# A change to a kernel

A Trainium2 kernel in raw Bass. Each change is traced through the code before it is run; then its result is given, and at the end why.

## The inputs

From the reference program:

~~~python
kernel_name = 'mk_adaln_ffn_d1_seqx_r8_8c658a'
~~~

The reference program's inputs, by name, type and shape:

~~~text
x: float32 [8, 128, 512]
condB_coeff: float32 [8]
mask_Bx4096x4096_ik1: int32 [8, 512, 512]
L0_cond_W: float32 [512, 512]
L0_cond_b: float32 [512]
L0_ffn_gate_w: float32 [16, 512]
L0_ffn_bias: float32 [16]
L0_ffn_Wg: float32 [16, 256, 512]
L0_ffn_Wu: float32 [16, 256, 512]
L0_ffn_Wd: float32 [16, 512, 256]
L0_ffn_Sg: float32 [256, 512]
L0_ffn_Su: float32 [256, 512]
L0_ffn_Sd: float32 [512, 256]
~~~

## The kernel

This version passes the check below. Parts that the changes do not touch are left out, as marked.

~~~python
from contextlib import ExitStack
import concourse.bass as bass
from concourse import mybir
F32 = mybir.dt.float32
F32R = mybir.dt.float32r
BF16 = mybir.dt.bfloat16
I32 = mybir.dt.int32
U32 = mybir.dt.uint32
ALU = mybir.AluOpType
ACT = mybir.ActivationFunctionType
AX_X = mybir.AxisListType.X
P = 128
LOG_P = 7
TOPK = 4
WORD_BITS = 24
AHEAD = 3
PAIR = 2
MARK = 64
def const_layout(E, n_slots):
    return {
        "ident": P, "before": P, "ones": P, "column": P, "slot": n_slots, "power": n_slots,
        "expert": E, "upto": E * E, "below": E * E, "run": E + 2, "token1": 1, "trash": 1,
    }
def adaln_ffn(nc, xT, x, coeff, mask, WT, bias_cond, gateT, bias_gate, WguT, WdT, SguT, SdT, consts, out):
    n_tiles = xT.shape[0]
    H = x.shape[2]
    KH = H // P
    E = gateT.shape[2]
    KI = WdT.shape[2]
    I = KI * P
    NT = n_tiles * P
    ROW = H + E
    MIN_SLOTS = TOPK * n_tiles
    MAX_SLOTS = MIN_SLOTS + E - 1
    NS = 2 * WORD_BITS
    assert MAX_SLOTS <= NS
    SH = n_tiles
    with ExitStack() as ctx:
        def sb(name, shape, dt=F32):
            return ctx.enter_context(nc.sbuf_tensor(name, shape, dt))
        def bank(name):
            return ctx.enter_context(nc.psum_tensor(name, [P, 512], F32))
        def sem(name):
            return ctx.enter_context(nc.semaphore(name))
        h_rows = nc.dram_tensor("h_rows", [NT, ROW], F32, kind="Internal").ap()
        raw_gu = [sb(f"raw_gu{i}", [P, KH, 2 * I]) for i in range(2)]
        raw_d = [sb(f"raw_d{i}", [P, KI, H]) for i in range(2)]
        gu_hi = sb("gu_hi", [P, 2, KH, 2 * I], F32R)
        gu_lo = sb("gu_lo", [P, 2, KH, 2 * I], F32R)
# ... lines 50 to 69 left out
        const, at = {}, 0
# ... lines 71 to 76 left out
        slot_b = sb("slot_b", [P, NS, E], BF16)
# ... lines 78 to 84 left out
        idxf = sb("idxf", [P, PAIR, 8])
        hot = sb("hot", [P, PAIR, E, TOPK])
        wsum = sb("wsum", [P, n_tiles])
        winv = sb("winv", [P, n_tiles])
        cw = sb("cw", [P, n_tiles, E])
        sel = sb("sel", [P, n_tiles, E], F32R)
        sel_all = sb("sel_all", [P, E], F32R)
        pos_i = sb("pos_i", [P, n_tiles * E], I32)
        sl_i = sb("sl_i", [P, n_tiles * E], I32)
        col_b = sb("col_b", [P, E, n_tiles], BF16)
        sl_f = sb("sl_f", [P, n_tiles, E])
        sl_b = sb("sl_b", [P, n_tiles, E], BF16)
        nt_i = sb("nt_i", [P, E], I32)
        nt_f = sb("nt_f", [P, E])
        end_f = sb("end_f", [P, E])
        base_f = sb("base_f", [P, E])
        active = sb("active", [P, E])
        active_e = sb("active_e", [P, E])
        rank = sb("rank", [P, E])
        last_run = sb("last_run", [P, 1])
        run_f = sb("run_f", [P, NS])
        run_i = sb("run_i", [1, NS], I32)
        run_odd = sb("run_odd", [1, NS], I32)
        first = sb("first", [P, NS])
        first_i = sb("first_i", [1, NS], I32)
        runs_f = sb("runs_f", [P, E + 2])
        runs_i = sb("runs_i", [1, E + 2], I32)
        words_f = sb("words_f", [P, 8])
        words = sb("words", [1, 8], I32)
        AV = sb("AV", [P, n_tiles, 2, NS, E], BF16)
        found = sb("found", [P, NS])
        pad = sb("pad", [P, NS])
        take_i = sb("take_i", [P, NS], U32)
        give_i = sb("give_i", [P, NS], U32)
        cw_row = sb("cw_row", [P, E])
        cw_col = sb("cw_col", [P, MAX_SLOTS])
        scratch = raw_mask[:].rearrange("p a b -> p (a b)")
        def part(start, *shape):
            n = 1
            for d in shape:
                n *= d
            v = scratch[:, start:start + n].bitcast(F32)
            return v.rearrange("p (a b) -> p a b", a=shape[0])
        ended = part(0, NS, E)
        ended_a = part(NS * E, NS, E)
        begun = part(2 * NS * E, NS, E)
        tri = part(3 * NS * E, E, E)
        at_run = part(3 * NS * E, E + 2, E)
        at = 3 * NS * E + (E + 2) * E
        B = [scratch[:, at + i * NT // 2:at + (i + 1) * NT // 2].bitcast(BF16).rearrange("p (c t) -> p c t", t=n_tiles)
             for i in range(2)]
        at += NT
        hot_e = scratch[:, at:at + NS * E // 2].bitcast(BF16).rearrange("p (s e) -> p s e", e=E)
        flags = part(at + NS * E // 2, 2, NS)
        ps_a = [bank(f"ps_a{i}") for i in range(2)]
        ps_b = [bank(f"ps_b{i}") for i in range(2)]
        ps_t = [bank(f"ps_t{i}") for i in range(2)]
        ps_z = bank("ps_z")
        ps_g = bank("ps_g")
        ps_gate = [ps_g, ps_z]
        PIECES = [slice(0, KH // 2), slice(KH // 2, KH)]
        (s_small, s_whi, s_wlo, s_xhi, s_xlo, s_sign, s_cond, s_h, s_hT, s_hThi, s_hTlo,
         s_gate, s_gwhi, s_gwlo, s_sig, s_cw, s_cwst, s_sel, s_pos, s_words, s_dve, s_B, s_list, s_idx,
         s_up, s_silu, s_zmul, s_zT, s_zhi, s_zlo, s_down, s_ysh, s_yex, s_trash,
         s_guhi, s_gulo, s_dhi, s_dlo, s_xgT, s_xghi, s_xglo, s_cwsel, s_scat, s_done, s_bias, s_eq, s_av, s_avp,
         s_ranked, s_hot) = [
            sem(n) for n in (
                "small whi wlo xhi xlo sign cond h hT hThi hTlo gate gwhi gwlo sig cw cwst sel pos "
                "words dve B list idx up silu zmul zT zhi zlo down ysh yex trash guhi gulo dhi dlo xgT xghi xglo "
                "cwsel scat done bias eq av avp ranked hot").split()]
        s_w = [sem(f"w{i}") for i in range(len(PIECES))]
        s_sw = [sem(f"sw{i}") for i in range(len(PIECES) + 1)]
        s_xT = [sem(f"xT{i}") for i in range(2)]
        s_hst = [sem(f"hst{i}") for i in range(2)]
        s_mask = [sem(f"mask{i}") for i in range(2)]
        s_xnat = [sem(f"xnat{i}") for i in range(2)]
        s_yst = [sem(f"yst{i}") for i in range(2)]
        s_rawgu = [sem(f"rawgu{i}") for i in range(2)]
        s_rawd = [sem(f"rawd{i}") for i in range(2)]
        s_gath = [sem(f"gath{i}") for i in range(AHEAD)]
        N_SMALL = 3
        N_SPLIT = 5
        SPLIT_SHARED = [3, 5, 7]
        SPLIT_AT = SH - 2
        ACT_AV, POOL_AV = range(0, n_tiles // 2), range(n_tiles // 2, n_tiles)
        lists_after = {3: range(0, 3), 4: range(3, 7), 5: range(7, 12), 6: range(12, E)}
        def slots(eng, inner, last):
            eng.wait_ge(s_words, 1)
            count = eng.value_load(words[0:1, 0:1], min_val=MIN_SLOTS, max_val=MAX_SLOTS)
            def step(s):
                if s + 1 < MIN_SLOTS:
                    inner(s)
                    step(s + 1)
                elif s + 1 == MAX_SLOTS:
                    last(s)
                else:
                    with eng.If(count > s + 1):
                        inner(s)
                        step(s + 1)
                    with eng.Else():
                        last(s)
            step(0)
        def flag_words(eng, kind):
            return [eng.value_load(words[0:1, 1 + 2 * kind + i:2 + 2 * kind + i], min_val=0, max_val=(1 << WORD_BITS) - 1)
                    for i in range(2)]
        def flag(pair, s):
            return (pair[s // WORD_BITS] >> (s % WORD_BITS)) & 1
        class Next:
            def __init__(self, eng):
                self.eng = eng
                eng.wait_ge(s_words, 1)
                self.word = flag_words(eng, 0)
                self.at = {}
            def look(self, s):
                run = self.eng.value_load(run_i[0:1, s:s + 1], min_val=0, max_val=E - 1)
                self.at[s] = (self.eng.snap(flag(self.word, s)), self.eng.snap(run & 1), run)
            def loads(self, s):
                return (((self.at[s][2] + 1) >> 1) + 1) * 16
            def branch(self, s, split, keep):
                is_next, odd, _ = self.at[s]
                with self.eng.If(is_next > 0):
                    with self.eng.If(odd > 0):
                        split(0)
                    with self.eng.Else():
                        split(1)
                with self.eng.Else():
                    keep()
            def split(self, s, done, counted, n, split):
                def keep():
                    self.eng.wait_ge(done, counted)
                    self.eng.sem_inc(done, n)
                self.branch(s, split, keep)
        block = ctx.enter_context(nc.Block())
        @block.sync
        def _(sp):
            def tile_in(t):
                if t >= 2:
                    sp.wait_ge(s_xhi, t - 1)
                    sp.wait_ge(s_xlo, t - 1)
                    sp.wait_ge(s_sign, t - 1)
                sp.dma_start(raw_xT[t % 2][:], xT[t]).then_inc(s_xT[t % 2], 16)
                sp.dma_start(raw_mask[:, t % 2, :], mask[t].rearrange("p k n -> p (k n)")).then_inc(s_mask[t % 2], 16)
            sp.dma_start(raw_xT[0][:], xT[0]).then_inc(s_xT[0], 16)
            for p, done in zip(PIECES, s_w):
                sp.dma_start(raw_gu[0][:, p], WT[:, p]).then_inc(done, 16)
            sp.dma_start(raw_mask[:, 0, :], mask[0].rearrange("p k n -> p (k n)")).then_inc(s_mask[0], 16)
            sp.dma_start(b_cond[:], bias_cond).then_inc(s_bias, 16)
            sp.dma_start(c_col[:], coeff).then_inc(s_bias, 16)
            tile_in(1)
            for dst, src in ((raw_gate[:], gateT), (b_gate[:], bias_gate), (k_all[:], consts)):
                sp.dma_start(dst, src).then_inc(s_small, 16)
            for t in range(n_tiles):
                if t + 2 < n_tiles:
                    tile_in(t + 2)
                if t in (1, 2):
                    p = PIECES[t - 1]
                    sp.dma_start(raw_gu[1][:, p], SguT[:, p]).then_inc(s_sw[t - 1], 16)
                if t == 3:
                    sp.dma_start(raw_d[1][:], SdT).then_inc(s_sw[2], 16)
# ... lines 244 to 246 left out
            sp.dma_start(h_rows.rearrange("(t p) c -> p t c", p=P)[:, :, H:ROW], cw[:]).then_inc(s_cwst, 16)
            def load(e1, i, raw, weights, done):
                sp.dma_start(raw[i][:], weights[bass.ds(e1 - 1, 1), :, :, :].rearrange("e p k n -> (e p) k n"))\
                    .then_inc(done[i], 16)
            def run_in(e1, i):
                load(e1, i, raw_gu, WguT, s_rawgu)
                load(e1, i, raw_d, WdT, s_rawd)
            def residual_in(m):
                sp.dma_start(x_nat[m % 2], x[m]).then_inc(s_xnat[m % 2], 16)
            def rows_out(m):
                sp.wait_ge(s_ysh, m + 1)
                sp.dma_start(out[m * P:(m + 1) * P, :], y[m % 2][:]).then_inc(s_yst[m % 2], 16)
                if m + 2 < SH:
                    residual_in(m + 2)
# ... lines 261 to 265 left out
            for m in range(3):
                rows_out(m)
            sp.wait_ge(s_words, 1)
            sp.wait_ge(s_whi, N_SPLIT)
            sp.wait_ge(s_wlo, N_SPLIT)
            for r in range(2):
                run_in(sp.value_load(runs_i[0:1, r:r + 1], min_val=1, max_val=E), r)
            for m in range(3, SH - 1):
                rows_out(m)
            def next_but_one(s, i, e1):
                sp.wait_ge(s_guhi, 2 * (s + 1))
                sp.wait_ge(s_gulo, 2 * (s + 1))
                load(e1, i, raw_gu, WguT, s_rawgu)
                sp.wait_ge(s_dhi, s + 1)
                sp.wait_ge(s_dlo, s + 1)
                load(e1, i, raw_d, WdT, s_rawd)
            def slot(s):
                with sp.If(sp.value_load(first_i[0:1, s:s + 1], min_val=0, max_val=1) > 0):
                    run = sp.value_load(run_i[0:1, s:s + 1], min_val=0, max_val=E - 1)
                    e1 = sp.value_load(runs_i[0:1, bass.ds(run + 2, 1)], min_val=0, max_val=E)
                    with sp.If(e1 > 0):
                        known = sp.value_load(runs_i[0:1, bass.ds(run + 2, 1)], min_val=1, max_val=E)
                        with sp.If((run & 1) > 0):
                            next_but_one(s, 1, known)
                        with sp.Else():
                            next_but_one(s, 0, known)
            def inner(s):
                slot(s)
                if s == 0:
                    rows_out(SH - 1)
            slots(sp, inner, lambda s: None)
            sp.wait_ge(s_done, 1)
        def gather(pool, s):
            if s >= AHEAD:
                pool.wait_ge(s_xgT, s - AHEAD + 1)
                pool.wait_ge(s_cwsel, s - AHEAD + 1)
            pool.indirect_dma_start(xg[s % AHEAD][:], None, h_rows, bass.IndirectOffsetOnAxis(ap=take_i[:, s:s + 1], axis=0))\
                .then_inc(s_gath[s % AHEAD], 16)
        @block.gpsimd
        def _(pool):
            for t in range(n_tiles):
                pool.wait_ge(s_mask[t % 2], 16 * (t // 2 + 1))
                if t >= 2:
                    pool.wait_ge(s_cond, t - 1)
                pool.tensor_scalar(sign[t % 2][:], raw_mask[:, t % 2, :], 2, -1, ALU.mult, ALU.add).then_inc(s_sign, 1)
            def experts_of_slots():
                pool.wait_ge(s_ranked, 2)
                pool.tensor_tensor(hot_e, begun, ended, ALU.subtract).then_inc(s_hot, 1)
            pool.wait_ge(s_small, 16 * N_SMALL)
            for t in POOL_AV:
                pool.wait_ge(s_eq, t + 1)
                pool.tensor_scalar(AV[:, t, 0], AV[:, t, 1], const["token1"], None, ALU.mult).then_inc(s_avp, 1)
            experts_of_slots()
            pool.wait_ge(s_idx, 2)
            for q in s_hst:
                pool.wait_ge(q, 16 * (n_tiles // 2))
            pool.wait_ge(s_cwst, 16)
            for s in range(AHEAD):
                gather(pool, s)
            pool.wait_ge(s_dhi, 1)
            pool.tensor_tensor(d_lo[:, 0], raw_d[0][:], d_hi[:, 0], ALU.subtract).then_inc(s_dlo, 1)
            def scatter(s):
                pool.wait_ge(s_yex, s + 1)
                if s == 0:
                    pool.wait_ge(s_trash, 16)
                    for i in range(2):
                        pool.wait_ge(s_yst[i], 16 * (SH // 2))
                if s:
                    pool.wait_ge(s_scat, 16 * s)
                pool.indirect_dma_start(out, bass.IndirectOffsetOnAxis(ap=give_i[:, s:s + 1], axis=0), y[s % 2][:], None,
                                        compute_op=ALU.add).then_inc(s_scat, 16)
            after = Next(pool)
            def d_low(s):
                after.split(s - 1, s_dlo, s, 1, lambda i: halves(pool, i, s))
            def halves(eng, i, s):
                eng.wait_ge(s_dhi, s + 1)
                eng.tensor_tensor(d_lo[:, i], raw_d[i][:], d_hi[:, i], ALU.subtract).then_inc(s_dlo, 1)
            def inner(s):
                if AHEAD <= s + 2 < MAX_SLOTS:
                    gather(pool, s + 2)
                if s:
                    d_low(s)
                after.look(s)
                if s >= 2:
                    scatter(s - 2)
            def last(s):
                d_low(s)
                scatter(s - 2)
                scatter(s - 1)
                scatter(s)
                if s + 1 < MAX_SLOTS:
                    pool.wait_ge(s_gath[(s + 1) % AHEAD], 16 * ((s + 1) // AHEAD + 1))
                pool.wait_ge(s_scat, 16 * (s + 1))
                pool.sem_inc(s_done, 1)
            slots(pool, inner, last)
        @block.scalar
        def _(act):
            def high_of(dst, src):
                act.copy(dst, src).then_inc(s_whi, 1)
            def x_hi(t):
                if t >= n_tiles:
                    return
                act.wait_ge(s_xT[t % 2], 16 * (t // 2 + 1))
                if t >= 2:
                    act.wait_ge(s_cond, t - 1)
                act.copy(xT_hi[t % 2][:], raw_xT[t % 2][:]).then_inc(s_xhi, 1)
            x_hi(0)
            for p, done in zip(PIECES, s_w):
                act.wait_ge(done, 16)
                high_of(gu_hi[:, 0, p], raw_gu[0][:, p])
            x_hi(1)
            act.wait_ge(s_small, 16 * N_SMALL)
            act.copy(gate_hi[:], raw_gate[:]).then_inc(s_gwhi, 1)
            for t in range(n_tiles + 1):
# ... lines 380 to 383 left out
                if t in SPLIT_SHARED[:2]:
                    n = SPLIT_SHARED.index(t)
                    act.wait_ge(s_sw[n], 16)
                    high_of(gu_hi[:, 1, PIECES[n]], raw_gu[1][:, PIECES[n]])
                if t == SPLIT_SHARED[2]:
                    act.wait_ge(s_sw[2], 16)
                    high_of(d_hi[:, 1], raw_d[1][:])
                if t >= PAIR + 1 and t % PAIR or t == n_tiles:
                    j = (t - PAIR) // PAIR
                    act.wait_ge(s_gate, PAIR * (j + 1))
                    at = slice(PAIR * j, PAIR * (j + 1))
                    act.activation(scores[:, at], ps_gate[j % 2][:, at.start * E:at.stop * E], ACT.Sigmoid).then_inc(s_sig, 1)
            def silu_of(m):
                act.wait_ge(s_up, m + 1)
                if m >= 2:
                    act.wait_ge(s_zT, m - 1)
                act.activation(silu[m % 2][:], ps_a[m % 2][:, 0:I], ACT.Silu).then_inc(s_silu, 1)
            def zT_hi_of(m):
                act.wait_ge(s_zT, m + 1)
                if m >= 2:
                    act.wait_ge(s_down, m - 1)
                act.copy(zT_hi[m % 2][:], ps_z[:, 0:I]).then_inc(s_zhi, 1)
            for m in range(SH):
                silu_of(m)
                if m:
                    zT_hi_of(m - 1)
                if m == 1:
                    for t in ACT_AV:
                        act.wait_ge(s_eq, t + 1)
                        act.activation(AV[:, t, 0], AV[:, t, 1], ACT.Copy, scale=const["token1"]).then_inc(s_av, 1)
                if m == SPLIT_AT:
                    act.wait_ge(s_rawgu[0], 16)
                    for p in PIECES:
                        act.copy(gu_hi[:, 0, p], raw_gu[0][:, p]).then_inc(s_guhi, 1)
                    act.wait_ge(s_rawd[0], 16)
                    act.copy(d_hi[:, 0], raw_d[0][:]).then_inc(s_dhi, 1)
            def row_hi(s):
                act.wait_ge(s_xgT, s + 1)
                act.wait_ge(s_up, SH + s - 1)
                act.copy(xT_hi[s % 2][:], ps_t[s % 2][:]).then_inc(s_xghi, 1)
            def weighted(s):
                act.wait_ge(s_down, SH + s + 1)
                act.wait_ge(s_cwsel, s + 1)
                if s < 2:
                    act.wait_ge(s_yst[s % 2], 16 * (SH // 2))
                else:
                    act.wait_ge(s_scat, 16 * (s - 1))
                act.activation(y[s % 2][:], ps_b[s % 2][:], ACT.Copy, scale=cw_col[:, s:s + 1]).then_inc(s_yex, 1)
            row_hi(0)
            after = Next(act)
            def d_high(s):
                def split(i):
                    act.wait_ge(s_rawd[i], after.loads(s - 1))
                    act.wait_ge(s_down, SH + s - 1)
                    act.copy(d_hi[:, i], raw_d[i][:]).then_inc(s_dhi, 1)
                after.split(s - 1, s_dhi, s, 1, split)
            def high(s):
                def others():
                    zT_hi_of(SH + s - 1)
                    if s >= 2:
                        weighted(s - 2)
                def split(i):
                    act.wait_ge(s_rawgu[i], after.loads(s))
                    act.wait_ge(s_up, SH + s)
                    act.copy(gu_hi[:, i, PIECES[0]], raw_gu[i][:, PIECES[0]]).then_inc(s_guhi, 1)
                    others()
                    act.copy(gu_hi[:, i, PIECES[1]], raw_gu[i][:, PIECES[1]]).then_inc(s_guhi, 1)
                    row_hi(s + 1)
                def keep():
                    act.wait_ge(s_guhi, 2 * (s + 1))
                    act.sem_inc(s_guhi, 2)
                    others()
                    row_hi(s + 1)
                after.branch(s, split, keep)
            def inner(s):
                if s:
                    d_high(s)
                high(s)
                after.look(s + 1)
                silu_of(SH + s)
            def last(s):
                d_high(s)
                zT_hi_of(SH + s - 1)
                weighted(s - 2)
                silu_of(SH + s)
                weighted(s - 1)
                zT_hi_of(SH + s)
                weighted(s)
# ... lines 472 to 474 left out
        def _(dve):
            step = [0]
            def link(ins):
                step[0] += 1
                ins.then_inc(s_dve, 1)
            def linked():
                dve.wait_ge(s_dve, step[0])
            def chain(ins):
                link(ins)
                linked()
            def x_lo(t):
                if t >= n_tiles:
                    return
                dve.wait_ge(s_xhi, t + 1)
                if t >= 2:
                    dve.wait_ge(s_cond, t - 1)
                dve.tensor_tensor(xT_lo[t % 2][:], raw_xT[t % 2][:], xT_hi[t % 2][:], ALU.subtract).then_inc(s_xlo, 1)
            split = [0]
            def low_of(dst, src, high):
                split[0] += 1
                dve.wait_ge(s_whi, split[0])
                dve.tensor_tensor(dst, src, high, ALU.subtract).then_inc(s_wlo, 1)
            def route(j):
                tiles = range(PAIR * j, PAIR * (j + 1))
# ... lines 499 to 515 left out
                with nc.allow_low_precision(reason="0 and 1"):
                    dve.tensor_reduce(sel[:, at], hot[:], AX_X, ALU.add).then_inc(s_sel, 1)
                dve.wait_ge(s_sel, j + 1)
                for t in tiles:
                    dve.scalar_tensor_tensor(cw[:, t], sel[:, t].bitcast(F32), wsum[:, t:t + 1], scores[:, t],
                                             ALU.mult, ALU.mult).then_inc(s_cw, 1)
            x_lo(0)
            for p in PIECES:
                low_of(gu_lo[:, 0, p], raw_gu[0][:, p], gu_hi[:, 0, p])
            x_lo(1)
            dve.wait_ge(s_gwhi, 1)
            dve.tensor_tensor(gate_lo[:], raw_gate[:], gate_hi[:], ALU.subtract).then_inc(s_gwlo, 1)
            link(dve.tensor_copy(before_r[:], const["before"]))
            link(dve.tensor_copy(ones_r[:], const["ones"]))
            link(dve.tensor_copy(column_b[:], const["column"].unsqueeze(2).broadcast_to([P, P, n_tiles])))
            link(dve.tensor_scalar(slot_b[:], const["slot"].unsqueeze(2).broadcast_to([P, NS, E]), float(MARK), None, ALU.add))
            dve.wait_ge(s_bias, 32)
            for t in range(n_tiles + 1):
                if t < n_tiles:
# ... lines 535 to 538 left out
                    dve.scalar_tensor_tensor(h_nat[t % 2][:], ps_b[t % 2][:], c_col[:, t:t + 1], b_cond[:],
                                             ALU.mult, ALU.add).then_inc(s_h, 1)
                    dve.wait_ge(s_h, 2 * t + 1)
                    dve.tensor_tensor(h_nat[t % 2][:], h_nat[t % 2][:], ps_a[t % 2][:], ALU.add).then_inc(s_h, 1)
                x_lo(t + 2)
                if t:
                    dve.wait_ge(s_hThi, t)
                    dve.tensor_tensor(hT_lo[:, t - 1], ps_t[(t - 1) % 2][:], hT_hi[:, t - 1], ALU.subtract).then_inc(s_hTlo, 1)
                if t in SPLIT_SHARED[:2]:
                    p = PIECES[SPLIT_SHARED.index(t)]
# ... lines 549 to 554 left out
            with nc.allow_low_precision(reason="counts up to the number of tiles"):
                dve.tensor_reduce(sel_all[:], sel[:].bitcast(F32).rearrange("p t e -> p e t"), AX_X, ALU.add).then_inc(s_sel, 1)
            dve.wait_ge(s_sign, n_tiles)
            def zmul(m):
                dve.wait_ge(s_silu, m + 1)
                dve.tensor_tensor(silu[m % 2][:], silu[m % 2][:], ps_a[m % 2][:, I:2 * I], ALU.mult).then_inc(s_zmul, 1)
            def zT_lo_of(m):
                dve.wait_ge(s_zhi, m + 1)
                if m >= 2:
                    dve.wait_ge(s_down, m - 1)
                dve.tensor_tensor(zT_lo[m % 2][:], ps_z[:, 0:I], zT_hi[m % 2][:], ALU.subtract).then_inc(s_zlo, 1)
            def shared_out(m):
                dve.wait_ge(s_down, m + 1)
                dve.wait_ge(s_xnat[m % 2], 16 * (m // 2 + 1))
                dve.wait_ge(s_hst[m % 2], 16 * (n_tiles // 2))
                if m >= 2:
                    dve.wait_ge(s_yst[m % 2], 16 * (m // 2))
                dve.tensor_tensor(y[m % 2][:], x_nat[m % 2], ps_b[m % 2][:], ALU.add).then_inc(s_ysh, 1)
            def counts():
                dve.wait_ge(s_pos, 1)
                pos, many = ps_g[:, 0:n_tiles * E], ps_g[:, n_tiles * E:n_tiles * E + E]
                link(dve.tensor_copy(pos_i[:], pos))
                chain(dve.tensor_scalar(nt_i[:], many, float(P - 1), None, ALU.add))
                link(dve.tensor_scalar(sl_i[:], pos_i[:], LOG_P, None, ALU.arith_shift_right))
                chain(dve.tensor_scalar(nt_i[:], nt_i[:], LOG_P, None, ALU.arith_shift_right))
                link(dve.tensor_scalar(pos_i[:], pos_i[:], P - 1, None, ALU.bitwise_and))
                chain(dve.tensor_copy(nt_f[:], nt_i[:]))
                link(dve.tensor_copy(sl_f[:], sl_i[:]))
                link(dve.tensor_copy(col_b[:].rearrange("p e t -> p t e"), pos_i[:].rearrange("p (t e) -> p t e", e=E)))
                chain(dve.tensor_tensor(tri, nt_f[:].unsqueeze(1).broadcast_to(by_e), upto, ALU.mult))
                link(dve.tensor_scalar(active[:], nt_f[:], 1.0, None, ALU.min))
                chain(dve.tensor_reduce(end_f[:], tri, AX_X, ALU.add))
                chain(dve.tensor_tensor(base_f[:], end_f[:], nt_f[:], ALU.subtract))
                chain(dve.tensor_tensor(sl_f[:], sl_f[:], base_f[:].unsqueeze(1).broadcast_to([P, n_tiles, E]), ALU.add))
                chain(dve.scalar_tensor_tensor(sl_b[:], sel[:].bitcast(F32), float(MARK), sl_f[:], ALU.mult, ALU.add))
            by_e, by_s, by_r = [P, E, E], [P, NS, E], [P, E + 2, E]
            upto = const["upto"].rearrange("p (a b) -> p a b", a=E)
            below = const["below"].rearrange("p (a b) -> p a b", a=E)
            def rank_runs():
                chain(dve.tensor_tensor(tri, active[:].unsqueeze(1).broadcast_to(by_e), below, ALU.mult))
                for at_slot, bound in ((ended, end_f), (begun, base_f)):
                    dve.tensor_tensor(at_slot, const["slot"].unsqueeze(2).broadcast_to(by_s),
                                      bound[:].unsqueeze(1).broadcast_to(by_s), ALU.is_ge).then_inc(s_ranked, 1)
                dve.wait_ge(s_ranked, 1)
                link(dve.tensor_reduce(rank[:], tri, AX_X, ALU.add))
                link(dve.tensor_tensor(ended_a, ended, active[:].unsqueeze(1).broadcast_to(by_s), ALU.mult))
                link(dve.tensor_tensor(active_e[:], active[:], const["expert"], ALU.mult))
                linked()
            def name_runs():
                link(dve.tensor_tensor(active_e[:], active_e[:], active[:], ALU.add))
                link(dve.tensor_reduce(run_f[:], ended_a, AX_X, ALU.add))
                link(dve.tensor_tensor(at_run, rank[:].unsqueeze(1).broadcast_to(by_r),
                                       const["run"].unsqueeze(2).broadcast_to(by_r), ALU.is_equal))
                link(dve.scalar_tensor_tensor(last_run[:], active[:, E - 1:E], -1.0, rank[:, E - 1:E], ALU.add, ALU.add))
                linked()
                link(dve.tensor_tensor(at_run, at_run, active_e[:].unsqueeze(1).broadcast_to(by_r), ALU.mult))
                link(dve.memset(first[:, 0:1], 1.0))
                link(dve.tensor_tensor(first[:, 1:NS], run_f[:, 1:NS], run_f[:, 0:NS - 1], ALU.not_equal))
                link(dve.tensor_copy(run_i[:], run_f[0:1, :]))
                linked()
                link(dve.tensor_reduce(runs_f[:], at_run, AX_X, ALU.add))
                link(dve.tensor_scalar(run_odd[:], run_i[:], 1, None, ALU.bitwise_and))
                link(dve.tensor_copy(first_i[:], first[0:1, :]))
                link(dve.tensor_scalar(flags[:, 0, :], run_f[:], last_run[:, 0:1], None, ALU.is_lt))
                linked()
            def pack_words():
                link(dve.tensor_copy(runs_i[:], runs_f[0:1, :]))
                link(dve.tensor_tensor(flags[:, 0, :], flags[:, 0, :], first[:], ALU.mult))
                link(dve.tensor_copy(flags[0:1, 1, :], run_odd[:]))
                linked()
                chain(dve.tensor_tensor(flags[0:1], flags[0:1], const["power"][0:1].unsqueeze(1).broadcast_to([1, 2, NS]), ALU.mult))
                link(dve.tensor_copy(words_f[0:1, 0:1], end_f[0:1, E - 1:E]))
                chain(dve.tensor_reduce(words_f[0:1, 1:5], flags[0:1].rearrange("p k (w b) -> p (k w) b", w=2), AX_X, ALU.add))
                dve.tensor_copy(words[0:1, 0:5], words_f[0:1, 0:5]).then_inc(s_words, 1)
            def chosen():
                for t in range(n_tiles):
                    dve.tensor_tensor(AV[:, t, 1], sl_b[:, t].unsqueeze(1).broadcast_to(by_s), slot_b[:], ALU.is_equal)\
                        .then_inc(s_eq, 1)
            def tile_numbers():
                for t in range(n_tiles):
                    if t in ACT_AV:
                        dve.wait_ge(s_av, t + 1)
                    else:
                        dve.wait_ge(s_avp, POOL_AV.index(t) + 1)
                    dve.wait_ge(s_eq, t + 1)
                    last = dve.tensor_scalar(AV[:, t, 1], AV[:, t, 1], float(t), None, ALU.mult)
                    last.then_inc(s_eq, 1)
            def columns(*experts):
                for e in experts:
                    if e >= 2:
                        dve.wait_ge(s_list, e - 1)
                    dve.tensor_tensor(B[e % 2], column_b[:], col_b[:, e, :].unsqueeze(1).broadcast_to([P, P, n_tiles]),
                                      ALU.is_equal).then_inc(s_B, 1)
            def indices():
                dve.wait_ge(s_list, E)
                chain(dve.tensor_copy(pad[:], ps_g[:, 0:NS]))
                chain(dve.scalar_tensor_tensor(found[:], ps_g[:, NS:2 * NS], float(P), pad[:], ALU.mult, ALU.add))
                link(dve.tensor_scalar(pad[:], found[:], 0.0, const["trash"], ALU.is_equal, ALU.mult))
                chain(dve.tensor_scalar(found[:], found[:], -1.0, None, ALU.add))
                dve.tensor_scalar(take_i[:], found[:], 0.0, None, ALU.max).then_inc(s_idx, 1)
                dve.tensor_tensor(give_i[:], found[:], pad[:], ALU.add).then_inc(s_idx, 1)
            for m in range(SH):
                zmul(m)
                if m:
                    zT_lo_of(m - 1)
                if m >= 2:
                    shared_out(m - 2)
                if m == 0:
                    counts()
                if m == 1:
                    chosen()
                if m == 2:
                    columns(0, 1)
                    tile_numbers()
                if m == 3:
                    columns(2)
                    rank_runs()
                    columns(3)
                if m == 4:
                    columns(4)
                    name_runs()
                    columns(5, 6)
                    pack_words()
                if m == 5:
                    columns(*range(7, 12))
                if m == 6:
                    columns(*range(12, E))
                    indices()
                if m == SPLIT_AT:
                    for n, p in enumerate(PIECES):
                        dve.wait_ge(s_guhi, n + 1)
                        dve.tensor_tensor(gu_lo[:, 0, p], raw_gu[0][:, p], gu_hi[:, 0, p], ALU.subtract).then_inc(s_gulo, 1)
            def row_lo(s):
                dve.wait_ge(s_gath[s % AHEAD], 16 * (s // AHEAD + 1))
                if s:
                    dve.wait_ge(s_cwsel, s)
                dve.tensor_tensor_reduce(cw_row[:], xg[s % AHEAD][:, H:ROW], hot_e[:, s, :], 1.0, 0.0, ALU.mult, ALU.add,
                                         cw_col[:, s:s + 1]).then_inc(s_cwsel, 1)
                dve.wait_ge(s_xghi, s + 1)
                dve.wait_ge(s_up, SH + s - 1)
                dve.tensor_tensor(xT_lo[s % 2][:], ps_t[s % 2][:], xT_hi[s % 2][:], ALU.subtract).then_inc(s_xglo, 1)
            shared_out(SH - 2)
            dve.wait_ge(s_hot, 1)
            row_lo(0)
            after = Next(dve)
            def low(s):
                def piece(i, n):
                    dve.wait_ge(s_guhi, 2 * (s + 1) + n + 1)
                    p = PIECES[n]
                    dve.tensor_tensor(gu_lo[:, i, p], raw_gu[i][:, p], gu_hi[:, i, p], ALU.subtract).then_inc(s_gulo, 1)
                def split(i):
                    dve.wait_ge(s_up, SH + s)
                    piece(i, 0)
                    zT_lo_of(SH + s - 1)
                    piece(i, 1)
                    row_lo(s + 1)
                def keep():
                    dve.wait_ge(s_gulo, 2 * (s + 1))
                    dve.sem_inc(s_gulo, 2)
                    zT_lo_of(SH + s - 1)
                    row_lo(s + 1)
                after.branch(s, split, keep)
            def inner(s):
                low(s)
                after.look(s + 1)
                zmul(SH + s)
                if s == 0:
                    shared_out(SH - 1)
            def last(s):
                zT_lo_of(SH + s - 1)
                zmul(SH + s)
                zT_lo_of(SH + s)
# ... lines 727 to 729 left out
        def _(pe):
            def product(dst, pairs, which=None):
                n = len(pairs)
                for i in which or range(n):
                    lhs, rhs = pairs[i]
                    last = pe.matmul(dst, lhs, rhs, start=(i == 0), stop=(i == n - 1))
                return last
            def three(lhi, llo, rhi, rlo, chunks):
                return [(lhs[:, k], rhs(k)) for lhs, rhs in ((lhi, rhi), (lhi, rlo), (llo, rhi)) for k in range(chunks)]
            def fixed(w, *at):
                return lambda k: w[(slice(None),) + at + (k,)]
# ... lines 741 to 757 left out
            def turn(t):
                pe.wait_ge(s_h, 2 * (t + 1))
                pe.wait_ge(s_small, 16 * N_SMALL)
                if t >= 2:
                    pe.wait_ge(s_hTlo, t - 1)
                for k in range(KH):
                    last = pe.transpose(ps_t[t % 2][:, k * P:(k + 1) * P], h_nat[t % 2][:, k * P:(k + 1) * P], const["ident"])
                last.then_inc(s_hT, 1)
            def gate(t):
                pe.wait_ge(s_hThi, t + 1)
                pe.wait_ge(s_hTlo, t + 1)
                pe.wait_ge(s_gwlo, 1)
                j = t // PAIR
                if j >= 2:
                    pe.wait_ge(s_sig, j - 1)
                product(ps_gate[j % 2][:, t * E:(t + 1) * E], three(hT_hi[:, t], hT_lo[:, t], fixed(gate_hi), fixed(gate_lo), KH))\
                    .then_inc(s_gate, 1)
# ... lines 775 to 781 left out
            UP = 3 * KH
            THIRDS = [range(0, UP // 3), range(UP // 3, 2 * UP // 3), range(2 * UP // 3, UP)]
            def up_pairs(m, gh, gl):
                if m < SH:
                    return three(hT_hi[:, m], hT_lo[:, m], gh, gl, KH)
                i = m % 2
                return three(xT_hi[i], xT_lo[i], gh, gl, KH)
            def up(m, pairs, part):
                if part == 0 and m >= 2:
                    pe.wait_ge(s_zmul, m - 1)
                last = product(ps_a[m % 2][:], pairs, THIRDS[part])
                if part == 2:
                    last.then_inc(s_up, 1)
            def turn_z(m):
                pe.wait_ge(s_zmul, m + 1)
                if m == 0:
                    pe.wait_ge(s_sig, n_tiles // PAIR)
                if m:
                    pe.wait_ge(s_zlo, m)
                for k in range(KI):
                    last = pe.transpose(ps_z[:, k * P:(k + 1) * P], silu[m % 2][:, k * P:(k + 1) * P], const["ident"])
                last.then_inc(s_zT, 1)
            def down(m, dh, dl):
                s = m - SH
                pe.wait_ge(s_zhi, m + 1)
                if s >= 0:
                    pe.wait_ge(s_dhi, s + 1)
                if 2 <= m < SH + 2:
                    pe.wait_ge(s_ysh, m - 1)
# ... lines 811 to 814 left out
                if s >= 0:
                    pe.wait_ge(s_dlo, s + 1)
                product(ps_b[m % 2][:], pairs, range(KI, 2 * KI))
                pe.wait_ge(s_zlo, m + 1)
                product(ps_b[m % 2][:], pairs, range(2 * KI, 3 * KI)).then_inc(s_down, 1)
            def positions():
                pe.wait_ge(s_sel, n_tiles // PAIR + 1)
                pe.wait_ge(s_sig, n_tiles // PAIR)
                flat = sel[:].rearrange("p t e -> p (t e)")
                for t in range(n_tiles - 1):
                    n = n_tiles - 1 - t
                    pe.matmul(ps_g[:, (t + 1) * E:n_tiles * E], ones_r[:], sel[:, t:t + 1, :].broadcast_to([P, n, E]),
                              start=(t == 0), stop=False, skip_group_check=True)
                pe.matmul(ps_g[:, 0:n_tiles * E], before_r[:], flat, start=False, stop=True, skip_group_check=True)
                pe.matmul(ps_g[:, n_tiles * E:n_tiles * E + E], ones_r[:], sel_all[:], start=True, stop=True,
                          skip_group_check=True).then_inc(s_pos, 1)
            def make_list(e):
                pe.wait_ge(s_B, e + 1)
                pe.wait_ge(s_eq, 2 * n_tiles)
                for t in range(n_tiles):
                    last = pe.matmul(ps_g[:, 0:2 * NS], B[e % 2][:, :, t], AV[:, t, :, :, e],
                                     start=(e == 0 and t == 0), stop=(e == E - 1 and t == n_tiles - 1))
                last.then_inc(s_list, 1)
            def turn_rows(s):
                pe.wait_ge(s_gath[s % AHEAD], 16 * (s // AHEAD + 1))
                if s >= 2:
                    pe.wait_ge(s_xglo, s - 1)
                for k in range(KH):
                    last = pe.transpose(ps_t[s % 2][:, k * P:(k + 1) * P], xg[s % AHEAD][:, k * P:(k + 1) * P], const["ident"])
                last.then_inc(s_xgT, 1)
            pe.wait_ge(s_h, 2 * n_tiles)
            pe.wait_ge(s_hTlo, n_tiles)
            pe.wait_ge(s_whi, N_SPLIT)
            pe.wait_ge(s_wlo, N_SPLIT)
            sh_gu = (fixed(gu_hi, 1), fixed(gu_lo, 1))
            sh_d = (fixed(d_hi, 1), fixed(d_lo, 1))
            for m in range(SH):
# ... lines 852 to 854 left out
                    turn_z(m - 1)
                up(m, pairs, 1)
                if m == 0:
                    positions()
                up(m, pairs, 2)
                if m:
                    down(m - 1, *sh_d)
                for e in lists_after.get(m, ()):
                    make_list(e)
            turn_rows(0)
            pe.wait_ge(s_words, 1)
            odd_words = flag_words(pe, 1)
            def run_weights(s):
                odd = flag(odd_words, s)
                g = pe.snap(odd * (KH * 2 * I), min_val=0, max_val=KH * 2 * I)
                d = pe.snap(odd * (KI * H), min_val=0, max_val=KI * H)
                def moving(w, base, n):
                    flat = w[:].rearrange("p w k n -> p (w k n)")
                    return lambda k: flat[:, bass.ds(base + k * n, n)]
                return ((moving(gu_hi, g, 2 * I), moving(gu_lo, g, 2 * I)), (moving(d_hi, d, H), moving(d_lo, d, H)))
            d_of = {-1: sh_d}
            def begin(s):
                gu_w, d_of[s] = run_weights(s)
                m = SH + s
                pairs = up_pairs(m, *gu_w)
                pe.wait_ge(s_guhi, 2 * (s + 1))
                pe.wait_ge(s_xghi, s + 1)
                up(m, pairs, 0)
                turn_z(m - 1)
                pe.wait_ge(s_gulo, 2 * (s + 1))
                up(m, pairs, 1)
                def finish():
                    pe.wait_ge(s_xglo, s + 1)
                    up(m, pairs, 2)
                    down(m - 1, *d_of[s - 1])
                return finish
            def inner(s):
                finish = begin(s)
                turn_rows(s + 1)
                finish()
            def last(s):
                begin(s)()
                turn_z(SH + s)
                down(SH + s, *d_of[s])
            slots(pe, inner, last)
def kernel(x, condB_coeff, mask_Bx4096x4096_ik1, L0_cond_W, L0_cond_b, L0_ffn_gate_w, L0_ffn_bias,
# ... lines 901 to 904 left out
    def rows(a):
        a = np.asarray(a)
        a = a.reshape(*a.shape[:-2], a.shape[-2] // P, P, a.shape[-1])
        return np.ascontiguousarray(np.swapaxes(a, -3, -2))
    def turned(a):
        return rows(np.swapaxes(np.asarray(a), -1, -2))
    def spread(a):
        return np.ascontiguousarray(np.broadcast_to(np.asarray(a), (P, a.shape[0])))
    def constants(E, n_tokens):
        i, n = np.arange(P), 2 * WORD_BITS
        e = np.arange(E)
        row = {
            "ident": i[:, None] == i, "before": i[:, None] < i, "ones": np.ones((P, P)), "column": i,
            "slot": np.arange(n), "power": 2.0 ** (np.arange(n) % WORD_BITS), "expert": e,
            "upto": (e[None] <= e[:, None]).ravel(), "below": (e[None] < e[:, None]).ravel(),
            "run": np.arange(E + 2), "token1": i[:, None] + 1, "trash": n_tokens + 1 + i[:, None],
        }
        return np.concatenate([np.broadcast_to(row[k], (P, w)).astype(np.float32)
                               for k, w in const_layout(E, n).items()], axis=1)
# ... lines 924 to 939 left out
    args = [nc.dram_tensor(n, a.shape, mybir.dt.from_np(a.dtype), kind="ExternalInput").ap() for n, a in arrays.items()]
    n_tokens, H = x.shape[0] * x.shape[1], x.shape[2]
    out = nc.dram_tensor("out", (n_tokens + P, H), F32, kind="ExternalOutput").ap()
# ... lines 943 to 946 left out
~~~

## The check

Each version is built for the chip and then run in the instruction-level simulator with its race detector on. The run must end, and the outputs must be finite and agree with the reference within bounds. A version can fail by a data race, a semaphore race, a deadlock, NaN or inf, wrong values, a read of memory that it has not written, or a refusal by the build. The simulator fills memory that was never written with NaN and refuses most reads of bytes that still belong to an earlier tile.

## Change 1, to the kernel above

~~~diff
--- before.py
+++ after.py
@@ -99,6 +99,9 @@
         end_f = sb("end_f", [P, E])
         base_f = sb("base_f", [P, E])
         active = sb("active", [P, E])
+        active_b = sb("active_b", [P, E], BF16)
+        ends = sb("ends", [P, E], BF16)
+        bases = sb("bases", [P, E], BF16)
         active_e = sb("active_e", [P, E])
         rank = sb("rank", [P, E])
         last_run = sb("last_run", [P, 1])
@@ -125,9 +128,8 @@
                 n *= d
             v = scratch[:, start:start + n].bitcast(F32)
             return v.rearrange("p (a b) -> p a b", a=shape[0])
-        ended = part(0, NS, E)
-        ended_a = part(NS * E, NS, E)
-        begun = part(2 * NS * E, NS, E)
+        ended, ended_a, begun = [
+            scratch[:, i * NS * E:i * NS * E + NS * E // 2].bitcast(BF16).rearrange("p (s e) -> p s e", e=E) for i in range(3)]
         tri = part(3 * NS * E, E, E)
         at_run = part(3 * NS * E, E + 2, E)
         at = 3 * NS * E + (E + 2) * E
@@ -166,8 +168,8 @@
         N_SPLIT = 5
         SPLIT_SHARED = [3, 5, 7]
         SPLIT_AT = SH - 2
-        ACT_AV, POOL_AV = range(0, n_tiles // 2), range(n_tiles // 2, n_tiles)
-        lists_after = {3: range(0, 3), 4: range(3, 7), 5: range(7, 12), 6: range(12, E)}
+        ACT_AV, POOL_AV = range(0, n_tiles // 2), range(n_tiles - 1, n_tiles)
+        lists_after = {3: range(0, 2), 4: range(2, 4), 5: range(4, 10), 6: range(10, E)}
         def slots(eng, inner, last):
             eng.wait_ge(s_words, 1)
             count = eng.value_load(words[0:1, 0:1], min_val=MIN_SLOTS, max_val=MAX_SLOTS)
@@ -295,6 +297,10 @@
                     rows_out(SH - 1)
             slots(sp, inner, lambda s: None)
             sp.wait_ge(s_done, 1)
+        def first_run_low(eng, n):
+            eng.wait_ge(s_guhi, n + 1)
+            p = PIECES[n]
+            eng.tensor_tensor(gu_lo[:, 0, p], raw_gu[0][:, p], gu_hi[:, 0, p], ALU.subtract).then_inc(s_gulo, 1)
         def gather(pool, s):
             if s >= AHEAD:
                 pool.wait_ge(s_xgT, s - AHEAD + 1)
@@ -316,6 +322,7 @@
                 pool.wait_ge(s_eq, t + 1)
                 pool.tensor_scalar(AV[:, t, 0], AV[:, t, 1], const["token1"], None, ALU.mult).then_inc(s_avp, 1)
             experts_of_slots()
+            first_run_low(pool, 0)
             pool.wait_ge(s_idx, 2)
             for q in s_hst:
                 pool.wait_ge(q, 16 * (n_tiles // 2))
@@ -404,9 +411,9 @@
                     act.wait_ge(s_down, m - 1)
                 act.copy(zT_hi[m % 2][:], ps_z[:, 0:I]).then_inc(s_zhi, 1)
             for m in range(SH):
-                silu_of(m)
                 if m:
                     zT_hi_of(m - 1)
+                silu_of(m)
                 if m == 1:
                     for t in ACT_AV:
                         act.wait_ge(s_eq, t + 1)
@@ -591,13 +598,16 @@
             upto = const["upto"].rearrange("p (a b) -> p a b", a=E)
             below = const["below"].rearrange("p (a b) -> p a b", a=E)
             def rank_runs():
+                link(dve.tensor_scalar(ends[:], end_f[:], float(MARK), None, ALU.add))
+                link(dve.tensor_scalar(bases[:], base_f[:], float(MARK), None, ALU.add))
+                link(dve.tensor_copy(active_b[:], active[:]))
                 chain(dve.tensor_tensor(tri, active[:].unsqueeze(1).broadcast_to(by_e), below, ALU.mult))
-                for at_slot, bound in ((ended, end_f), (begun, base_f)):
-                    dve.tensor_tensor(at_slot, const["slot"].unsqueeze(2).broadcast_to(by_s),
-                                      bound[:].unsqueeze(1).broadcast_to(by_s), ALU.is_ge).then_inc(s_ranked, 1)
+                for at_slot, bound in ((ended, ends), (begun, bases)):
+                    dve.tensor_tensor(at_slot, slot_b[:], bound[:].unsqueeze(1).broadcast_to(by_s), ALU.is_ge)\
+                        .then_inc(s_ranked, 1)
                 dve.wait_ge(s_ranked, 1)
                 link(dve.tensor_reduce(rank[:], tri, AX_X, ALU.add))
-                link(dve.tensor_tensor(ended_a, ended, active[:].unsqueeze(1).broadcast_to(by_s), ALU.mult))
+                link(dve.tensor_tensor(ended_a, ended, active_b[:].unsqueeze(1).broadcast_to(by_s), ALU.mult))
                 link(dve.tensor_tensor(active_e[:], active[:], const["expert"], ALU.mult))
                 linked()
             def name_runs():
@@ -631,12 +641,16 @@
                     dve.tensor_tensor(AV[:, t, 1], sl_b[:, t].unsqueeze(1).broadcast_to(by_s), slot_b[:], ALU.is_equal)\
                         .then_inc(s_eq, 1)
             def tile_numbers():
-                for t in range(n_tiles):
+                others = [t for t in range(n_tiles) if t not in ACT_AV and t not in POOL_AV]
+                dve.wait_ge(s_eq, n_tiles)
+                for t in others:
+                    link(dve.tensor_scalar(AV[:, t, 0], AV[:, t, 1], const["token1"], None, ALU.mult))
+                linked()
+                for t in (*others, *ACT_AV, *POOL_AV):
                     if t in ACT_AV:
-                        dve.wait_ge(s_av, t + 1)
-                    else:
+                        dve.wait_ge(s_av, ACT_AV.index(t) + 1)
+                    if t in POOL_AV:
                         dve.wait_ge(s_avp, POOL_AV.index(t) + 1)
-                    dve.wait_ge(s_eq, t + 1)
                     last = dve.tensor_scalar(AV[:, t, 1], AV[:, t, 1], float(t), None, ALU.mult)
                     last.then_inc(s_eq, 1)
             def columns(*experts):
@@ -654,9 +668,9 @@
                 dve.tensor_scalar(take_i[:], found[:], 0.0, None, ALU.max).then_inc(s_idx, 1)
                 dve.tensor_tensor(give_i[:], found[:], pad[:], ALU.add).then_inc(s_idx, 1)
             for m in range(SH):
-                zmul(m)
                 if m:
                     zT_lo_of(m - 1)
+                zmul(m)
                 if m >= 2:
                     shared_out(m - 2)
                 if m == 0:
@@ -667,23 +681,19 @@
                     columns(0, 1)
                     tile_numbers()
                 if m == 3:
-                    columns(2)
                     rank_runs()
-                    columns(3)
+                    columns(2, 3)
                 if m == 4:
-                    columns(4)
                     name_runs()
-                    columns(5, 6)
+                    columns(4, 5)
                     pack_words()
                 if m == 5:
-                    columns(*range(7, 12))
+                    columns(*range(6, 12))
                 if m == 6:
                     columns(*range(12, E))
                     indices()
                 if m == SPLIT_AT:
-                    for n, p in enumerate(PIECES):
-                        dve.wait_ge(s_guhi, n + 1)
-                        dve.tensor_tensor(gu_lo[:, 0, p], raw_gu[0][:, p], gu_hi[:, 0, p], ALU.subtract).then_inc(s_gulo, 1)
+                    first_run_low(dve, 1)
             def row_lo(s):
                 dve.wait_ge(s_gath[s % AHEAD], 16 * (s // AHEAD + 1))
                 if s:
~~~

### Trace

1. The hunks in order:
   - New SBUF tensors `active_b`, `ends` and `bases`, each [P, E] BF16.
   - `ended`, `ended_a` and `begun` become BF16 views in `scratch`.
   - `POOL_AV` shrinks to the last tile, and `lists_after` is redistributed.
   - `first_run_low` is new. Pool does piece 0 of `gu_lo[:, 0]` and the vector engine does piece 1, so both increment `s_gulo`.
   - On scalar, `zT_hi_of(m - 1)` now precedes `silu_of(m)`. On vector, `zT_lo_of(m - 1)` precedes `zmul(m)`.
   - `rank_runs` compares against `slot_b`.
   - `tile_numbers` computes some `AV[:, t, 0]` itself.
   - The `columns` calls are regrouped.

2. Sizes. `SH = n_tiles`, and m = 6 is used with `SPLIT_AT = SH - 2`; 8 tiles fits the schedule. `MAX_SLOTS = 32 + E - 1` must be at most 48, so E is at most 17; 16 is taken. The growth is three rows of 32 bytes, so no sum is needed.

3. Scratch views. `scratch[:, i*NS*E : i*NS*E + NS*E//2]` is NS*E/2 = 384 four-byte words, or 768 BF16 elements, which is [48, 16]. View i starts at word 768i and ends at 768i + 384. `tri` begins at 3*768, so nothing overlaps. The old users of `raw_mask` are over once vector has passed `dve.wait_ge(s_sign, n_tiles)`.

4. Are BF16 bounds exact? `end_f` is at most 47, so `ends` is at most 111; integers up to 256 are exact in BF16. `slot_b` holds slot + 64, so `slot_b >= end + 64` is the old test. The flags are 0 or 1. `run_f` is an FP32 output of a BF16 input, so the sum is not low precision.

5. Who writes the new names first? `ends`, `bases` and `active_b` are linked, then `chain(... tri ...)` waits for the full `s_dve` count before either comparison. `end_f`, `base_f` and `active` were completed by the chains in `counts`. `slot_b` was linked before the tile loop, and later `linked` waits cover it. `ended` is read after `s_ranked` 1. Pool's `hot_e` waits for `s_ranked` 2. `ended_a` closes under the final `linked()`. These are all ordered.

6. `tile_numbers`. `ACT_AV` = 0..3, `POOL_AV` = 7, and others = 4, 5, 6. `dve.wait_ge(s_eq, n_tiles)` means 8, all of `chosen`. Tiles 4 to 6 get `AV[:, t, 0]` by `link`, then `linked()`, and only then is `AV[:, t, 1]` overwritten. Tiles 0 to 3 wait for `s_av` 1 to 4, and tile 7 for `s_avp` 1. Could Pool's `wait_ge(s_eq, 8)` be met wrongly? The first eight increments are vector's `chosen` ones in queue order, so 8 always includes tile 7. `make_list` waits for 16, which covers every write. Token numbers up to 128 are exact in BF16.

7. Does the reordered shared loop deadlock? At m = 1, scalar's `zT_hi_of(0)` needs `s_zT` 1. PE issues `turn_z(0)` before the end of `up(1)`, and it needs `s_zmul` 1 from trip 0. At m = 2, `zT_hi_of(1)` needs `s_zT` 2, given after `s_zmul` 2. At m = 7, `zT_hi_of(6)` needs `s_down` 5, which is `down(4)`, finished in trip 5. Vector's `zT_lo_of(m - 1)` needs only `s_zhi` m. `turn_z` still waits for `s_zlo` m before rewriting `ps_z`, so the bank has no new overlap. No cycle appears.

8. List schedule.
   - m = 3: PE runs lists 0 and 1, columns ready from m = 2; vector's columns 2 and 3 need `s_list` 1 and 2.
   - m = 4: lists 2 and 3; columns 4 and 5 need 3 and 4.
   - m = 5: lists 4 to 9; columns 6 to 11 need 5 to 10, and list 9 needs only column 9.
   - m = 6: lists 10 to 15; column 12 needs `s_list` 11, that is list 10, whose column exists.

   `down(5)` needs `s_ysh` 4, from `shared_out(3)` in vector's trip 5. Every count is reachable. `s_words` is still produced at m = 4, before scalar's wait on `s_rawgu[0]` at m = 6.

9. Pool placement. `first_run_low(pool, 0)` waits for `s_guhi` 1, raised by scalar at m = 6. Scalar, PE and vector need from Pool up to there only `s_avp`, issued earlier. `s_hot` also precedes it. Thus no hang. The operands are SBUF and the same kind as Pool's existing `d_lo` subtraction. `raw_gu[0]` is covered because scalar waited for `s_rawgu[0]` before raising `s_guhi`. The old `gu_lo[:, 0]` was read by PE in the conditioning part; scalar's increment follows `s_up` counts that come after it on PE.

10. `s_gulo` now has two writers. Who waits for it? `begin(0)` on PE waits for 2, as does `next_but_one(0, ...)` on SP. The intended pair is Pool piece 0 and vector piece 1. Can a third increment stand in for Pool's? If slot 0 takes `keep`, vector itself does `wait_ge(s_gulo, 2)` before adding 2, so no. If it takes `split`, `piece(1, 0)` increments without waiting for `s_gulo`; its waits are `s_up` SH and `s_guhi` 3.

11. Is that third increment after Pool's? Before `low(0)`, vector executes `row_lo(0)`, which waits for `s_gath[0]` 16. Pool issues that gather after `first_run_low` on its own queue, after a wait on `s_idx`. The scalar path to `s_guhi` 3 also passes `row_hi(0)`, hence `s_xgT` 1 and the same gather. So Pool's subtraction precedes the gather in program order. The Trainium skill, GPSIMD page, warns that consecutive Pool instructions are no barrier between the cores, so strictly the completion is not forced before the gather's descriptors. Pool never waits for its own `s_gulo` increment. `dve.wait_ge(s_hot, 1)` shows a case where the same path was backed by an explicit wait.

12. How exposed is it? It needs slot 0 to be a one-slot run: the first active expert with at most 128 tokens, against a mean of 1024*4/16 = 256. The inputs do not settle that. With `keep`, every later increment follows vector's own wait for 2. In a split, Pool's subtraction would still have to outlast three gathers' issue, a gather's landing, a transpose and two engine passes.

13. Later reuse. SP reloads `raw_gu[0]` only after `s_gulo` 2, and scalar rewrites `gu_hi[:, 0]` after `s_up`, which follows PE's wait for 2. With both intended increments in the count, those are safe.

14. Weighing. Shapes, values, hangs and data ordering close. The riskiest new access is Pool's write of `gu_lo[:, 0, PIECES[0]]`, closed by `pe.wait_ge(s_gulo, 2 * (s + 1))`, with the third increment held behind the gather that Pool issues later. The remaining doubt is a semaphore race in the split branch of slot 0, conditional on data and on how Pool completion is ordered. The forecast leans to a pass.

Verdict before the run: it passes the check (chance of passing: 64 in 100).

### Result

The version failed with a semaphore race.

~~~text
SemaphoreRace: DVE (I-13620) increments semaphore 135:gulo from 2 to 3 and is not ordered after PE (I-17569)'s wait for it >= 2, which can be met by Pool (I-4335) (incremented it to 1) and also by this update: on hardware the wait may pass after either.
~~~

## Trying a fix

Step 11 found it: Pool (I-4335) and DVE's `first_run_low` supply PE (I-17569)'s two counts; DVE (I-13620), `piece(1, 0)`, raises 2 to 3 with no wait on Pool's increment. DVE must await both before `low(0)`; beside `s_hot` covers either branch.

~~~diff
--- before.py
+++ after.py
@@ -706,4 +706,5 @@
             shared_out(SH - 2)
             dve.wait_ge(s_hot, 1)
+            dve.wait_ge(s_gulo, 2)
             row_lo(0)
             after = Next(dve)
~~~

Only the two `first_run_low` increments exist when the vector engine reaches the new wait, so every later increment follows both. No cycle arises: Pool's piece needs only `s_guhi` 1 and earlier work, and `row_lo(0)` already depends on a gather that Pool issues afterwards. The wait adds no storage and shifts no count. A second fault hidden behind the first is the remaining risk; the other changed handoffs each have one producer. Chance of passing: 90 in 100.

The patched version passed the check.

The pass confirms that `dve.wait_ge(s_gulo, 2)` before `row_lo(0)` orders the vector engine's third increment after both first pieces; the patched version was not run on a chip. It cures the fault. With it `row_lo(0)` may no longer run beside Pool's subtraction, though it already needed a gather issued later. Since `keep` already waits for 2, a wait in `split` at s = 0 would also do.

## Why change 1 failed

A later increment is safe when it is ordered after the wait, or after the increments which that wait counted. The branch's own waits, for `s_up` SH and `s_guhi` 3, do not follow PE's wait, and neither of them waits for Pool's increment. In the kernel before the change the vector engine raised both first counts itself, ahead of the third in its FIFO queue.

On a chip the third increment follows a gather that Pool issues after its subtraction. The GPSIMD page says consecutive Pool instructions are no barrier between Q7 cores, so that page does not guarantee the subtraction's completion. If it were late, PE could read stale `gu_lo`; whether that occurs is not run.

The trace in hindsight. Steps 10 and 11 reached the right increment and noted that completion is not forced, but step 14 still leaned to a pass on the gather's issue order. Its claim that Pool's write of `gu_lo[:, 0, PIECES[0]]` is closed by PE's wait on `s_gulo` is false in the failing version, since that wait can pass on the vector engine's two increments alone.

Step 12 is false: "It needs slot 0 to be a one-slot run". The flag is `run_f` below `last_run`, multiplied by `first`, and `first[:, 0:1]` is set to 1. So slot 0 splits whenever there is more than one run, and run 0 being even selects `split(1)`. Reading `name_runs` and `pack_words` would have shown the race on nearly any input. The step's "three gathers' issue" is also too many: the third increment needs only the first gather, through `s_gath[0]` at 16.

Step 13 holds only on its own condition, "With both intended increments in the count", which nothing in the failing version enforces. SP's `sp.wait_ge(s_gulo, 2 * (s + 1))` in `next_but_one(0, 0, ...)` can be met by the same two vector increments, letting `raw_gu[0]` be reloaded while Pool may still read it. The patched version closes that too, because the vector engine cannot add a third count before Pool's has arrived.

Step 7's statement that `zT_lo_of(m - 1)` "needs only `s_zhi` m" is also false: from m = 3 on it waits for `s_down` m - 2 as well. This is harmless, because scalar's `zT_hi_of(m - 1)` waits for the same count before it raises `s_zhi`. Step 9's "only `s_avp`" leaves out `s_sign`, for which the vector engine waits before the shared loop; Pool raises it earlier still, so no hang follows.

To carry over. When a change moves one of two counted increments to another engine, check whether the remaining engine's next increment is ordered after every wait on the old total, or after both increments that make up that total. Pool's issuing a later gather does not prove that its earlier compute instruction has completed.
